# Earlier placement of the last quarter's transposes and gate matmuls within the shared-FFN block stream

A Trainium2 kernel in raw Bass, reviewed for correctness before it was run.

## The reference

~~~python
import numpy as np
import jax
import jax.numpy as jnp
def _softmax(x, axis=-1):
    return jax.nn.softmax(x, axis=axis)
def _gelu(x):
    return jax.nn.gelu(x, approximate=True)
def _silu(x):
    return jax.nn.silu(x)
def _sigmoid(x):
    return jax.nn.sigmoid(x)
def _layernorm(x, axis=-1, eps=1e-05):
    m = jnp.mean(x, axis=axis, keepdims=True)
    v = jnp.var(x, axis=axis, keepdims=True)
    return (x - m) / jnp.sqrt(v + eps)
def _scatter_add(tgt, idx, src, axis=0):
    return tgt.at[idx].add(src)
def _segment_sum(src, seg, n):
    return jax.ops.segment_sum(src, seg, n)
kernel_name = 'mk_adj_ffn_d1_adj_r2_495cfe'
def setup_inputs(seed: int=0):
    np.random.seed(seed)
    _w = jnp.asarray
    def _rec_inputs():
        import jax
        import jax.numpy as jnp
        _gk = jax.random.key(seed)
        x = 4.136e-05 + 0.9999 * jax.random.normal(jax.random.fold_in(_gk, 1), (2048, 256), jnp.float32)
        _a = jax.random.bernoulli(jax.random.fold_in(_gk, 2), 0.00195312, (2048, 2048))
        _a = jnp.logical_or(_a, jnp.swapaxes(_a, -1, -2))
        _af = _a.astype(jnp.float32)
        adj = _af
        return (x, adj)
    x, adj = _rec_inputs()
    def _L0_gnn_setup():
        import jax, jax.numpy as jnp
        import numpy as np
        N = 8192
        D_IN = 256
        D_OUT = 256
        AVG_DEG = 32.0
        key = jax.random.key(seed)
        k1, k2, k3, k4 = jax.random.split(key, 4)
        p = AVG_DEG / N
        adjacency = (jax.random.uniform(k1, (N, N)) < p).astype(jnp.float32)
        adjacency = jnp.maximum(adjacency, adjacency.T)
        node_degree = jnp.sum(adjacency, axis=1, keepdims=True) + 1.0
        x = jax.random.normal(k2, (N, D_IN), dtype=jnp.float32)
        W = jax.random.normal(k3, (D_IN, D_OUT), dtype=jnp.float32) * (1.0 / np.sqrt(D_IN))
        b = jax.random.normal(k4, (D_OUT,), dtype=jnp.float32) * 0.01
        return {'x': x, 'adjacency': adjacency, 'node_degree': node_degree, 'W': W, 'b': b}
    _L0_gnn_all = _L0_gnn_setup()
    _L0_gnn_in = {k: v for k, v in _L0_gnn_all.items() if k in ('W', 'b')}
    del _L0_gnn_all
    def _L0_ffn_setup():
        import jax, jax.numpy as jnp
        import numpy as np
        E = 8
        K = 1
        D = 256
        I = 1024
        B, T = (2, 1024)
        key = jax.random.key(seed)
        ks = jax.random.split(key, 7)
        s = 0.02
        x = jax.random.normal(ks[0], (B, T, D), jnp.float32)
        gate_w = jax.random.normal(ks[1], (E, D), jnp.float32) * s
        w1 = jax.random.normal(ks[2], (E, I, D), jnp.float32) * s
        w2 = jax.random.normal(ks[3], (E, D, I), jnp.float32) * s
        w3 = jax.random.normal(ks[4], (E, I, D), jnp.float32) * s
        sw1 = jax.random.normal(ks[5], (I, D), jnp.float32) * s
        sw2 = jax.random.normal(ks[6], (D, I), jnp.float32) * s
        return {'x': x, 'gate_w': gate_w, 'w1': w1, 'w2': w2, 'w3': w3, 'sw1': sw1, 'sw2': sw2}
    _L0_ffn_all = _L0_ffn_setup()
    _L0_ffn_in = {k: v for k, v in _L0_ffn_all.items() if k in ('gate_w', 'w1', 'w2', 'w3', 'sw1', 'sw2')}
    del _L0_ffn_all
    return {'x': x, 'adj': adj, 'L0_gnn_W': _L0_gnn_in['W'], 'L0_gnn_b': _L0_gnn_in['b'], 'L0_ffn_gate_w': _L0_ffn_in['gate_w'], 'L0_ffn_w1': _L0_ffn_in['w1'], 'L0_ffn_w2': _L0_ffn_in['w2'], 'L0_ffn_w3': _L0_ffn_in['w3'], 'L0_ffn_sw1': _L0_ffn_in['sw1'], 'L0_ffn_sw2': _L0_ffn_in['sw2']}
def reference(x, adj, L0_gnn_W, L0_gnn_b, L0_ffn_gate_w, L0_ffn_w1, L0_ffn_w2, L0_ffn_w3, L0_ffn_sw1, L0_ffn_sw2):
    import jax
    import jax.numpy as jnp
    def _L0_gnn_ref(x, adjacency, node_degree, W, b):
        import jax, jax.numpy as jnp
        import numpy as np
        N = 8192
        D_IN = 256
        D_OUT = 256
        AVG_DEG = 32.0
        n = adjacency.shape[0]
        a_hat = adjacency + jnp.eye(n, dtype=adjacency.dtype)
        dinv = jax.lax.rsqrt(node_degree)
        a_norm = dinv * a_hat * dinv
        pooled = a_norm @ x + x
        return jax.nn.relu(pooled @ W + b)
    def _L0_ffn_ref(x, gate_w, w1, w2, w3, sw1, sw2):
        import jax, jax.numpy as jnp
        import numpy as np
        E = 8
        K = 1
        D = 256
        I = 1024
        B, T = (2, 1024)
        xf = x.reshape(-1, D)
        logits = xf @ gate_w.T
        wts, idx = jax.lax.top_k(logits, K)
        wts = jax.nn.softmax(wts, axis=-1)
        comb = jnp.einsum('nke,nk->ne', jax.nn.one_hot(idx, E, dtype=xf.dtype), wts)
        h = jax.nn.silu(jnp.einsum('nd,eid->nei', xf, w1)) * jnp.einsum('nd,eid->nei', xf, w3)
        y = jnp.einsum('nei,edi->nd', h * comb[:, :, None], w2)
        y = y + jax.nn.gelu(xf @ sw1.T, approximate=False) @ sw2.T
        return y.reshape(x.shape)
    deg = jnp.maximum((adj != 0).astype(jnp.float32).sum(-1), 1.0)
    x = x + _L0_gnn_ref(_layernorm(x, axis=-1), adj, deg[..., None], L0_gnn_W, L0_gnn_b)
    x = x + _L0_ffn_ref(_layernorm(x, axis=-1)[None], L0_ffn_gate_w, L0_ffn_w1, L0_ffn_w2, L0_ffn_w3, L0_ffn_sw1, L0_ffn_sw2)[0]
    return x
_drawn_inputs = setup_inputs
def setup_inputs(seed=0):
    import zlib
    import numpy as np
    out = dict(_drawn_inputs(seed))
    spreads = {}
    factors = {'L0_gnn_b': 8.0}
    for name, (base, spread) in spreads.items():
        noise = np.random.default_rng([zlib.crc32(name.encode()), seed]).standard_normal(out[name].shape)
        drawn = base * np.exp(spread * noise) if base else spread * noise
        out[name] = jnp.asarray(drawn.astype(out[name].dtype))
    for name, factor in factors.items():
        out[name] = (out[name] * factor).astype(out[name].dtype)
    return out
~~~

## The kernel before

This version passed the check below.

Parts that the change does not touch are left out, as marked.

~~~python
from contextlib import ExitStack
import concourse.bass as bass
from concourse import mybir
F32 = mybir.dt.float32
F32R = mybir.dt.float32r
BF16 = mybir.dt.bfloat16
I32 = mybir.dt.int32
U32 = mybir.dt.uint32
ALU = mybir.AluOpType
ACT = mybir.ActivationFunctionType
AX_X = mybir.AxisListType.X
P = 128
BANK = 512
EPS = 1e-5
def gnn_moe(nc, x_in, adj_t, w_in, b_in, gate_t, experts, sw1_t, sw2_t, out):
    N, D = x_in.shape
    E = gate_t.shape[1]
    I = sw1_t.shape[1]
    NT = N // P
    KD = D // P
    NI = I // P
    QT = BANK // P
    NQ = NT // QT
    CJ = 2
    NC = NT // CJ
    RAW = 4
    TURN = NT - 4
    AR = 4
    HALF = 2 * P
    NB = 2 * NQ * NI
    STEPS = NT + E - 1
    WCOL = experts.shape[2]
    W2AT = 2 * KD * I
    EC = 12
    ECW = WCOL // EC
    ER = 4
    EP = [0, W2AT // 4, W2AT, WCOL]
    EUP = W2AT // ECW
    IH = I // BANK
    assert KD == 2 and IH == 2 and NT == NQ * QT and RAW % 2 == 0 and NC % RAW == 0
    ROW = D + 2
    sorted_x = nc.dram_tensor("sorted_x", (STEPS * P, ROW), F32, kind="Internal").ap()
    base = (nc.sbuf_base + 31) // 32 * 32
    top = [base]
    size = {F32: 4, F32R: 4, BF16: 2, I32: 4, U32: 4}
    def place(name, shape, dtype, at=None):
        n = size[dtype]
        for k in shape[1:]:
            n *= k
        n = (n + 31) // 32 * 32
        where = top if at is None else at
        t = nc.alloc_sbuf_tensor_at(name, shape, dtype, offset=where[0])
        where[0] += n
        assert where[0] <= nc.sbuf_usable_end, (name, where[0])
        return t
    resid = place("resid", [P, NT, D], F32)
    y_at = [top[0]]
    rows = place("rows", [P, NT, ROW], F32)
    norm = rows[:, :, 0:D]
    xfT_hi = place("xfT_hi", [P, 2, KD, BANK], F32R)
    xfT_lo = place("xfT_lo", [P, 2, KD, BANK], F32R)
    y_rows = place("y_rows", [P, STEPS, D], F32, y_at)
    assert y_at[0] <= top[0]
    gel = place("gel", [P, 2, HALF], F32)
    gel_hi = place("gel_hi", [P, 2, HALF], F32R)
    gel_lo = place("gel_lo", [P, 2, HALF], F32R)
    xs = place("xs", [P, 2, D], F32)
    xsT_hi = place("xsT_hi", [P, KD, P], F32R)
    xsT_lo = place("xsT_lo", [P, KD, P], F32R)
    ident = place("ident", [P, P], F32)
    ident_r = place("ident_r", [P, P], F32R)
    ones = place("ones", [P, P], BF16)
    before = place("before", [P, P], BF16)
    gate_r = place("gate_r", [P, KD, HALF], F32R)
    gate_raw = place("gate_raw", [P, KD, E], F32)
    e_less = place("e_less", [P, NT, E], F32)
    k128 = place("k128", [P, E, NT], F32)
    s_iota = place("s_iota", [P, STEPS, E], F32)
    upto = place("upto", [P, E, E], F32)
    eps = place("eps", [P, 1], F32)
    stats = place("stats", [P, QT, 6], F32)
    mv = place("mv", [P, QT, 2], F32)
    rstd = place("rstd", [P, QT], F32)
    std = place("std", [P, QT], F32)
    deg = place("deg", [P, QT], F32)
    dinv2 = place("dinv2", [P, QT], F32)
    logit = place("logit", [P, NT, E], F32)
    top1 = place("top1", [P, NT], F32)
    choice = place("choice", [P, NT], F32)
    hot = place("hot", [P, NT, E], F32)
    hot_b = place("hot_b", [P, NT, E], BF16)
    rank = place("rank", [P, NT, E], F32)
    r_a = place("r_a", [P, NT, E], F32)
    scan = place("scan", [P, 2, NT // 2 + NT, E], F32)
    tiles = place("tiles", [P, E], F32)
    ends = place("ends", [P, E], F32)
    ebase = place("ebase", [P, E], F32)
    r_e = place("r_e", [P, E, NT], F32)
    r_s = place("r_s", [P, STEPS, E], F32)
    pos_f = place("pos_f", [P, NT], F32)
    pos = place("pos", [P, NT], U32)
    step_f = place("step_f", [P, STEPS], F32)
    step_chunks = place("step_chunks", [P, STEPS], I32)
    step_i = place("step_i", [P, STEPS], I32)
    step_slot = place("step_slot", [P, STEPS], I32)
    end_i = place("end_i", [P, E], I32)
    table_use = place("table_use", [P, 1], F32)
    wt_e = place("wt_e", [P, STEPS], F32)
    wt_r = place("wt_r", [P, STEPS], F32)
    meta = place("meta", [P, STEPS, 2], F32)
    row_wt = place("row_wt", [P, STEPS], F32)
    row_token = place("row_token", [P, STEPS], U32)
    sw_at = [top[0]]
    sw1_hi = place("sw1_hi", [P, KD, I], F32R)
    sw1_lo = place("sw1_lo", [P, KD, I], F32R)
    sw2_r = place("sw2_r", [P, NI, 2, D], F32R)
    sil = place("sil", [P, I], F32, sw_at)
    hid = place("hid", [P, I], F32, sw_at)
    hidT_hi = place("hidT_hi", [P, NI, P], F32R, sw_at)
    hidT_lo = place("hidT_lo", [P, NI, P], F32R, sw_at)
    assert sw_at[0] <= top[0]
    zero_at = [top[0]]
    eraw = place("eraw", [P, ER, ECW], F32)
    zeros = place("zeros", [P, ROW], F32, zero_at)
    front = [top[0]]
    ering = place("ering", [P, 2, 2, WCOL], F32R)
    zz = place("zz", [P, NT, 2, D], F32R, front)
    araw = place("araw", [P, RAW, CJ, BANK], F32, front)
    a_hi = place("a_hi", [P, AR, BANK], F32R, front)
    a_lo = place("a_lo", [P, AR, BANK], F32R, front)
    sw1_raw = place("sw1_raw", [P, KD, I], F32, front)
    sw2_raw = place("sw2_raw", [P, NI, D], F32, front)
    w_raw = place("w_raw", [P, KD, D], F32, front)
    w_hi = place("w_hi", [P, KD, D], F32R, front)
    w_lo = place("w_lo", [P, KD, D], F32R, front)
    bias = place("bias", [P, D], F32, front)
    agg_at = [front[0]]
    xnT_hi = place("xnT_hi", [P, 2, KD, P], F32R, front)
    xnT_lo = place("xnT_lo", [P, 2, KD, P], F32R, front)
    agg = place("agg", [P, QT, D], F32, agg_at)
    count = place("count", [P, 2, CJ, BANK], BF16, front)
    assert front[0] <= top[0], (front[0], top[0])
    LAST = (NQ - 2) * 2 * NI
    STD_AT, XF_AT, GATE_AT, RANKS_AT = 6, 10, 12, 13
    DVE_AT = 20
    with ExitStack() as ctx:
        bank = [ctx.enter_context(nc.psum_tensor(f"bank{i}", [P, BANK], F32)) for i in range(8)]
        def xf_bank(q, b):
            return bank[(0 if q == NQ - 1 else 4) + b]
        def logit_bank(q, b):
            return bank[(0 if q == NQ - 1 else 6) + b]
        def shared_bank(hq, k):
            return bank[(6 if hq % 2 else 2) + k]
        def sem(name):
            return ctx.enter_context(nc.semaphore(name))
        x_loaded = [sem(f"x_loaded{g}") for g in range(NQ)]
        bias_loaded = sem("bias_loaded")
        w_loaded = sem("w_loaded")
        shared_loaded = sem("shared_loaded")
        gate_loaded = sem("gate_loaded")
        adj_loaded = [sem(f"adj_loaded{r}") for r in range(RAW)]
        pad_zeroed = sem("pad_zeroed")
        consts = sem("consts")
        pool_self = sem("pool_self")
        dve_consts = sem("dve_consts")
        split_hi = sem("split_hi")
        split_lo = sem("split_lo")
        dve_self = sem("dve_self")
        var_ready = sem("var_ready")
        std_ready = sem("std_ready")
        ln_ready = sem("ln_ready")
        xnT_ps = sem("xnT_ps")
        xnT_hi_ok = sem("xnT_hi_ok")
        xnT_lo_ok = sem("xnT_lo_ok")
        z_ps = sem("z_ps")
        z_hi_ok = sem("z_hi_ok")
        z_ok = sem("z_ok")
        z_copied = sem("z_copied")
        bias_added = sem("bias_added")
        adj_hi_ok = sem("adj_hi_ok")
        adj_lo_ok = sem("adj_lo_ok")
        adj_counted = sem("adj_counted")
        agg_tile = sem("agg_tile")
        agg_sum = sem("agg_sum")
        deg_ps = sem("deg_ps")
        dinv_ok = sem("dinv_ok")
        agg_copied = sem("agg_copied")
        agg_free = sem("agg_free")
        xfT_ps = sem("xfT_ps")
        xfT_hi_ok = sem("xfT_hi_ok")
        xfT_lo_ok = sem("xfT_lo_ok")
        logit_ps = sem("logit_ps")
        logit_ok = sem("logit_ok")
        sh_ps = sem("sh_ps")
        sh_gelu = sem("sh_gelu")
        sh_hi = sem("sh_hi")
        sh_lo = sem("sh_lo")
        sh_used = sem("sh_used")
        sh_free = sem("sh_free")
        hot_ok = sem("hot_ok")
        rank_ps = sem("rank_ps")
        routed = sem("routed")
        top1_ok = sem("top1_ok")
        exp_ok = sem("exp_ok")
        scattered = sem("scattered")
        ehi_first = [sem(f"ehi_first{h}") for h in range(3)]
        ehi_loaded = [sem(f"ehi_loaded{h}") for h in range(3)]
        eraw_loaded = [sem(f"eraw_loaded{s}") for s in range(ER)]
        elo_ok = sem("elo_ok")
        xs_loaded = [sem(f"xs_loaded{s}") for s in range(2)]
        xsT_ps = sem("xsT_ps")
        xsT_hi_ok = sem("xsT_hi_ok")
        xsT_lo_ok = sem("xsT_lo_ok")
        up_ps = sem("up_ps")
        silu_ok = sem("silu_ok")
        hid_ok = sem("hid_ok")
        hidT_ps = sem("hidT_ps")
        hidT_hi_ok = sem("hidT_hi_ok")
        hidT_lo_ok = sem("hidT_lo_ok")
        steps_done = sem("steps_done")
        y_copied = sem("y_copied")
        y_ok = sem("y_ok")
        meta_loaded = sem("meta_loaded")
        token_ok = sem("token_ok")
        x2_stored = sem("x2_stored")
        out_stored = sem("out_stored")
        def acc(it):
            return bank[it]
        def two_tiles(xfT, q, b):
            return xfT[:, q % 2, :, b * HALF:(b + 1) * HALF].rearrange("p k (t n) -> p t k n", t=2)
        block = ctx.enter_context(nc.Block())
        @block.sync
        def _(sp):
            def rows_of_x(g):
                sp.dma_start(resid[:, g * QT:(g + 1) * QT, :],
                             x_in[g * QT * P:(g + 1) * QT * P, :].rearrange("(t p) d -> p t d", p=P)
                             ).then_inc(x_loaded[g], 16)
            def chunk(q, c, n):
                if n is not None:
                    sp.wait_ge(adj_lo_ok, (n - RAW + 1) * CJ)
                    sp.wait_ge(adj_counted, (n - RAW + 1) * CJ)
                src = adj_t[c * CJ * P:(c + 1) * CJ * P, bass.ds(q * BANK, BANK)]
                sp.dma_start(araw[:, c % RAW, :, :], src.rearrange("(j p) i -> p j i", p=P)
                             ).then_inc(adj_loaded[c % RAW], 16)
            rows_of_x(0)
            for c in range(NC):
                if c + 1 < NQ:
                    rows_of_x(c + 1)
                chunk(0, c, c if c >= RAW else None)
            with sp.Fori(1, NQ) as q:
                for c in range(NC):
                    chunk(q, c, q * NC + c)
            sp.wait_ge(pad_zeroed, 16)
            for e in range(E):
                for c in range(EC):
                    n = e * EC + c
                    if n >= ER:
                        sp.wait_ge(elo_ok, n - ER + 1)
                    sp.dma_start(eraw[:, c % ER, :], experts[e, :, c * ECW:(c + 1) * ECW]
                                 ).then_inc(eraw_loaded[c % ER], 16)
        @block.gpsimd
        def _(pool):
            selfs = [0]
            def then_wait(ins):
                selfs[0] += 1
                ins.then_inc(pool_self, 1)
                pool.wait_ge(pool_self, selfs[0])
            then_wait(pool.memset(ident[:], 0.0))
            pool.affine_select(out=ident[:], in_=ident[:], compare_op=ALU.not_equal, fill=1.0, base=0,
                               pattern=[[-1, P]], channel_multiplier=1).then_inc(consts, 1)
            then_wait(pool.memset(zeros[:], 0.0))
            pool.memset(zeros[:, D:D + 1], float(2 * NT * P)).then_inc(consts, 1)
            pool.iota(rows[:, :, D:D + 1], pattern=[[P, NT], [0, 1]], base=0, channel_multiplier=1,
                      allow_small_or_imprecise_dtypes=True).then_inc(consts, 1)
            then_wait(pool.memset(ones[:], 1.0))
            pool.affine_select(out=before[:], in_=ones[:], compare_op=ALU.is_gt, fill=0.0, base=0,
                               pattern=[[1, P]], channel_multiplier=-1).then_inc(consts, 1)
            then_wait(pool.memset(upto[:], 1.0))
            pool.affine_select(out=upto[:], in_=upto[:], compare_op=ALU.is_ge, fill=0.0, base=0,
                               pattern=[[1, E], [-1, E]], channel_multiplier=0).then_inc(consts, 1)
            pool.iota(e_less[:], pattern=[[0, NT], [1, E]], base=-E, channel_multiplier=0,
                      allow_small_or_imprecise_dtypes=True).then_inc(consts, 1)
            pool.iota(k128[:], pattern=[[0, E], [P, NT]], base=0, channel_multiplier=0,
                      allow_small_or_imprecise_dtypes=True).then_inc(consts, 1)
            pool.iota(s_iota[:], pattern=[[1, STEPS], [0, E]], base=0, channel_multiplier=0,
                      allow_small_or_imprecise_dtypes=True).then_inc(consts, 1)
            def adj_lows(q, first, last):
                for j in range(first, last):
                    adj_low(j % (RAW * CJ), q * NT + j)
            def adj_low(u, n):
                pool.wait_ge(adj_hi_ok, n + 1)
                pool.tensor_tensor(a_lo[:, u % AR, :], araw[:, u // CJ, u % CJ, :],
                                   a_hi[:, u % AR, :].bitcast(F32), ALU.subtract).then_inc(adj_lo_ok, 1)
            def first_lows():
                pool.wait_ge(bias_loaded, 16)
                for t in range(NT):
                    adj_low(t % (RAW * CJ), t)
                    pool.wait_ge(z_copied, t + 1)
                    pool.tensor_tensor(norm[:, t, :], norm[:, t, :], bias[:], ALU.add).then_inc(bias_added, 1)
            def shared_lows(first, n):
                if n == 0:
                    return
                def one(u, m):
                    pool.wait_ge(sh_hi, m + 1)
                    pool.tensor_tensor(gel_lo[:, u, :], gel[:, u, :], gel_hi[:, u, :].bitcast(F32),
                                       ALU.subtract).then_inc(sh_lo, 1)
                if n == 2:
                    for u in range(2):
                        one(u, first + u)
                else:
                    with pool.Fori(0, n // 2) as m:
                        for u in range(2):
                            one(u, m * 2 + (first + u))
            def expert_high(e, slot, h, loaded=ehi_loaded):
                src = experts[bass.ds(e, 1), :, :].rearrange("a p n -> (a p) n")
                pool.dma_start(ering[:, slot, 0, EP[h]:EP[h + 1]], src[:, EP[h]:EP[h + 1]]
                               ).then_inc(loaded[h], 16)
            def expert(e, slot, last=None):
                if last is not None:
                    pool.wait_ge(xsT_ps, last)
                    expert_high(e, slot, 0)
                    expert_high(e, slot, 1)
                for c in range(EC):
                    if c * ECW == EP[2] // 2 and last is not None:
                        pool.wait_ge(steps_done, last)
                        expert_high(e, slot, 2)
                    if c * ECW in EP:
                        pool.wait_ge(ehi_loaded[EP.index(c * ECW)], e * 16)
                    pool.wait_ge(eraw_loaded[c % ER], (e * (EC // ER) + (c // ER + 1)) * 16)
                    pool.tensor_tensor(ering[:, slot, 1, c * ECW:(c + 1) * ECW], eraw[:, c % ER, :],
                                       ering[:, slot, 0, c * ECW:(c + 1) * ECW].bitcast(F32),
                                       ALU.subtract).then_inc(elo_ok, 1)
            first_lows()
            adj_lows(1, 0, AR)
            for q in range(1, NQ):
                adj_lows(q, AR, NT)
                if q < NQ - 1:
                    shared_lows((q - 1) * 2 * NI, NI)
                    for j in range(AR):
                        adj_lows(q + 1, j, j + 1)
                        shared_lows((q - 1) * 2 * NI + NI + j * NI // AR, NI // AR)
            shared_lows(LAST, 2)
            pool.wait_ge(agg_free, NT)
            for h in range(3):
                expert_high(0, 0, h, ehi_first)
                shared_lows(LAST + 2 + 2 * h, 2)
            shared_lows(LAST + 8, XF_AT - 6)
            pool.wait_ge(ln_ready, 2 * NT)
            for h in range(3):
                expert_high(1, 1, h)
                shared_lows(LAST + XF_AT + 2 + 2 * h, 2)
            shared_lows(LAST + XF_AT + 8, DVE_AT - XF_AT - 8)
            pool.wait_ge(pad_zeroed, 16)
            pool.wait_ge(routed, 2)
# ... lines 355 to 373 left out
        def _(act):
# ... lines 375 to 405 left out
            LATER = (6, 9)
# ... lines 407 to 461 left out
            for q in range(1, NQ):
# ... lines 463 to 476 left out
                if q < NQ - 1:
                    shared_blocks((q - 1) * 2 * NI, NI)
                    for j in range(AR):
                        adj_highs(q + 1, j, j + 1)
                        shared_blocks((q - 1) * 2 * NI + NI + j * NI // AR, NI // AR)
            shared_blocks(LAST, STD_AT)
            stds(2 * NQ - 1)
            shared_blocks(LAST + STD_AT, XF_AT - STD_AT)
            xfT_highs(NQ - 1)
            shared_blocks(LAST + XF_AT, 4 * NI - XF_AT)
            def load_rows(s, u, dep):
                if dep is not None:
# ... lines 489 to 537 left out
        def _(dve):
# ... lines 539 to 708 left out
            ZT = NT // 2
# ... lines 710 to 802 left out
        def _(pe):
# ... lines 804 to 947 left out
            for q in range(1, NQ):
# ... lines 949 to 952 left out
                if q < NQ - 1:
                    shared((q - 1) * 2 * NI, 2 * NI, {1: degrees_read(q)})
            shared(LAST, 4 * NI, {1: degrees_read(NQ - 1), XF_AT: lambda: xf_transposes(NQ - 1), GATE_AT: lambda: gate(NQ - 1),
                                  RANKS_AT: ranks})
            def rows_transpose(u, loads):
                pe.wait_ge(xs_loaded[u], loads * 16)
# ... lines 959 to 1025 left out
def kernel(x, adj, L0_gnn_W, L0_gnn_b, L0_ffn_gate_w, L0_ffn_w1, L0_ffn_w2, L0_ffn_w3, L0_ffn_sw1, L0_ffn_sw2):
# ... lines 1027 to 1047 left out
    args = [nc.dram_tensor(k, v.shape, mybir.dt.from_np(v.dtype), kind="ExternalInput").ap()
            for k, v in arrays.items()]
    out = nc.dram_tensor("out", np.asarray(x).shape, F32, kind="ExternalOutput").ap()
# ... lines 1051 to 1054 left out
~~~

## The change

During the last 32 shared-FFN blocks, the tensor engine also transposes the last quarter's normalised rows and computes its gate logits. The change moves the transposes from block 10 to block 9 and the gate from block 12 to block 11. Routing can then begin sooner while the shared blocks still fill the engines. The other engines take their split points from the same constants, so they follow the move.

~~~diff
--- before.py
+++ after.py
@@ -140,9 +140,9 @@
     agg = place("agg", [P, QT, D], F32, agg_at)
     count = place("count", [P, 2, CJ, BANK], BF16, front)
     assert front[0] <= top[0], (front[0], top[0])
     LAST = (NQ - 2) * 2 * NI
-    STD_AT, XF_AT, GATE_AT, RANKS_AT = 6, 10, 12, 13
+    STD_AT, XF_AT, GATE_AT, RANKS_AT = 6, 9, 11, 13
     DVE_AT = 20
     with ExitStack() as ctx:
         bank = [ctx.enter_context(nc.psum_tensor(f"bank{i}", [P, BANK], F32)) for i in range(8)]
         def xf_bank(q, b):
~~~

## The check

The check is the build for the chip, then a run in the instruction-level simulator with its race detector on. The run must end, and the outputs must be finite and agree with the reference within bounds. The ways it can end:

A. it passes
B. a data race: two accesses to the same memory (SBUF, PSUM or DRAM) that nothing orders, a PSUM bank conflict among them
C. a semaphore race: a wait that different increments can meet, or an increment or clear that is not ordered with a wait and can change what the wait sees
D. deadlock or hang: instructions wait on each other for ever, whether the build finds the cycle, the simulator stops, or the run times out
E. NaN or inf turns up in an output or on the way
F. wrong values: finite, but they differ from the reference by more than the check allows
G. a read of memory that was never written or still holds another tile's data, or an access out of bounds
H. the build refuses the kernel: no space, an operand or instruction that the hardware rules do not allow, or a check of the builder such as low-precision accumulation
I. the chip stops the program with an error

## The review, before the run

**Sizes.** NT=16, NQ=4, NI=8, so `LAST = (NQ - 2) * 2 * NI` = 32 and the tail has 4*NI = 32 blocks, indices 32 to 63. `gel`, `gel_hi` and `gel_lo` have two slots, and block m belongs in slot m % 2.

**Least trusted place: GpSimd's `shared_lows` with the new XF_AT.** Its general branch is `with pool.Fori(0, n // 2) as m:` with two bodies per trip. It is therefore exact only for even n, and slot u matches the block only if `first` is even. No assertion in the visible code guards either condition.

Tail blocks covered by GpSimd, as offsets from LAST:

| call | XF_AT=10 | XF_AT=9 |
|---|---|---|
| `shared_lows(LAST, 2)` | 0–1 | 0–1 |
| three calls around `ehi_first` | 2–7 | 2–7 |
| `shared_lows(LAST + 8, XF_AT - 6)` | n=4: 8–11 | n=3, one trip: 8–9 |
| `LAST + XF_AT + 2 + 2 * h` | 12–17 | 11–16 |
| `DVE_AT - XF_AT - 8` | n=2: 18–19 | n=3, one trip: 17–18 |
| total | 20 | 18 |

Offset 10 is dropped by the floor division. From there `one(0, LAST + 11)` works on slot 0, which belongs to even blocks. The second odd count drops offset 19.

**Does the shift corrupt data first?** `one(0, LAST+11)` waits for `sh_hi` ≥ LAST+12. At that point slot 0 still holds block LAST+10, because its reuse should wait for that block's low part. GpSimd therefore computes the right low part one index late. The later calls do the same, so this reads as a lag rather than a wrong operand or an unordered access.

**Count of `sh_lo`.** The q=1 and q=2 phases give 16 each, so 32. GpSimd then adds 18, reaching 50 instead of 52. `DVE_AT = 20` indicates that VectorE takes over the lows at offset 20. Nobody supplies the two increments for offsets 18 and 19.

TensorE must wait for the 51st low before block LAST+18's down projection. ScalarE cannot refill the two slots for offset 20 before those lows either. VectorE's first low then never comes. GpSimd has already moved on to `pool.wait_ge(routed, 2)` and the expert work, and it never returns to these blocks. The two-slot ring is stuck.

**ScalarE.** `shared_blocks(LAST + STD_AT, XF_AT - STD_AT)` now has n=3, and `shared_blocks(LAST + XF_AT, 4 * NI - XF_AT)` has n=23. The body is not shown. If it pairs blocks as GpSimd does, it performs 6+2+22 = 30 of 32.

ScalarE would then also enter `xfT_highs(NQ - 1)` before gelu of offset 8. TensorE may need that gelu to reach its hook at 9, which would stop the kernel even earlier. If the body handles odd counts, the GpSimd shortfall above is enough alone.

**TensorE hooks.** The dictionary already has odd keys (1 and 13), so 9 and 11 look legal. The keys 1, 9, 11 and 13 stay distinct and ordered.

**PSUM.** For the last quarter `xf_bank` and `logit_bank` both use banks 0 and 1, and `shared_bank` uses 2/3 or 6/7. Moving the hooks by one block does not change these sets.

**Expert loads.** `expert_high(1, 1, h)` still follows `pool.wait_ge(ln_ready, 2 * NT)`. Slot 0 still follows `agg_free`. Both are safe.

**Space, shapes, dtypes.** No allocation or operand changes. The one-trip loops are legal. A hidden evenness assertion would turn this into a build refusal, but the visible helper has none.

**Numerics.** Values would be unchanged if the run ended, but it should not end.

**Chances:** A 0.01, B 0.04, C 0.03, D 0.86, E 0.00, F 0.02, G 0.01, H 0.03, I 0.00.

Forecast: D

## The result

The version deadlocked.

~~~text
DeadlockException: Deadlock detected!
simulate(): machine quiescent with 46 timeline(s) still parked — deadlock:
  core 0 I-1657: parked on SemWait { wait: SyncWait { sync_type: semaphore, id: 145, ant_name: Some("sh_gelu"), wait_mode: sem_ge_reg, wait_value: None, wait_reg: Some("Activation_tmp_1649") }, receive_overhead_ns: 4 }
  core 0 I-2280: parked on SemWait { wait: SyncWait { sync_type: semaphore, id: 142, ant_name: Some("logit_ps"), wait_mode: sem_ge_imm, wait_value: Some(4), wait_reg: None }, receive_overhead_ns: 7 }
  core 0 I-2281: parked on DeviceAcquire { device: Engine { engine: DVE, component: WAIT_STAGE }, role: OTHER, parts: DeviceParts { mask: 65535, mode: 0 } }
  core 0 I-2283: parked on DeviceAcquire { device: Engine { engine: DVE, component: WAIT_STAGE }, role: OTHER, parts: DeviceParts { mask: 65535, mode: 0 } }
  core 0 I-2284: parked on DeviceAcquire { device: Engine { engine: DVE, component: WAIT_STAGE }, role: OTHER, parts: DeviceParts { mask: 65535, mode: 0 } }
  core 0 I-2286: parked on DeviceAcquire { device: Engine { engine: DVE, component: WAIT_STAGE }, role: OTHER, parts: DeviceParts { mask: 65535, mode: 0 } }
  core 0 I-251: parked on SemWait { wait: SyncWait { sync_type: semaphore, id: 166, ant_name: Some("elo_ok"), wait_mode: sem_ge_imm, wait_value: Some(1), wait_reg: None }, receive_overhead_ns: 0 }
  core 0 I-4085: parked on DeviceAcquire { device: Engine { engine: PE, component: WAIT_STAGE }, role: OTHER, parts: DeviceParts { mask: 65535, mode: 0 } }
  core 0 I-4085: parked on SemWait { wait: SyncWait { sync_type: semaphore, id: 147, ant_name: Some("sh_lo"), wait_mode: sem_ge_imm, wait_value: Some(41), wait_reg: None }, receive_overhead_ns: 29 }
  core 0 I-4086: parked on DeviceAcquire { device: Engine { engine: PE, component: WAIT_STAGE }, role: OTHER, parts: DeviceParts { mask: 65535, mode: 0 } }
  core 0 I-4087: parked on DeviceAcquire { device: Engine { engine: PE, component: WAIT_STAGE }, role: OTHER, parts: DeviceParts { mask: 65535, mode: 0 } }
  core 0 I-4088: parked on DeviceAcquire { device: Engine { engine: PE, component: WAIT_STAGE }, role: OTHER, parts: DeviceParts { mask: 65535, mode: 0 } }
  core 0 I-4090: parked on DeviceAcquire { device: Engine { engine: PE, component: WAIT_STAGE }, role: OTHER, parts: DeviceParts { mask: 65535, mode: 0 } }
  core 0 I-4091: parked on DeviceAcquire { device: Engine { engine: PE, component: WAIT_STAGE }, role: OTHER, parts: DeviceParts { mask: 65535, mode: 0 } }
[cut]
~~~

## The repair

A later version passed the same check. Against the failing version:

~~~diff
--- before.py
+++ after.py
@@ -135,19 +135,19 @@
     w_lo = place("w_lo", [P, KD, D], F32R, front)
     bias = place("bias", [P, D], F32, front)
     agg_at = [front[0]]
     xnT_hi = place("xnT_hi", [P, 2, KD, P], F32R, front)
     xnT_lo = place("xnT_lo", [P, 2, KD, P], F32R, front)
     agg = place("agg", [P, QT, D], F32, agg_at)
     count = place("count", [P, 2, CJ, BANK], BF16, front)
     assert front[0] <= top[0], (front[0], top[0])
     LAST = (NQ - 2) * 2 * NI
-    STD_AT, XF_AT, GATE_AT, RANKS_AT = 6, 9, 11, 13
+    STD_AT, XF_AT, GATE_AT, RANKS_AT = 6, 10, 13, 14
     DVE_AT = 20
     with ExitStack() as ctx:
         bank = [ctx.enter_context(nc.psum_tensor(f"bank{i}", [P, BANK], F32)) for i in range(8)]
         def xf_bank(q, b):
             return bank[(0 if q == NQ - 1 else 4) + b]
         def logit_bank(q, b):
             return bank[(0 if q == NQ - 1 else 6) + b]
         def shared_bank(hq, k):
             return bank[(6 if hq % 2 else 2) + k]
~~~

## Why

**Cause.** `STD_AT, XF_AT, GATE_AT, RANKS_AT = 6, 9, 11, 13` makes `XF_AT` odd. That constant also cuts the tail of shared blocks into pieces on ScalarE and GpSimd:

- ScalarE: `shared_blocks(LAST + STD_AT, XF_AT - STD_AT)`, now 3 blocks, then `xfT_highs(NQ - 1)`, then `shared_blocks(LAST + XF_AT, 4 * NI - XF_AT)`, now 23 blocks.
- GpSimd: `shared_lows(LAST + 8, XF_AT - 6)`, now 3, and `shared_lows(LAST + XF_AT + 8, DVE_AT - XF_AT - 8)`, also 3.

The printed GpSimd helper runs `with pool.Fori(0, n // 2) as m:` with two bodies, so a count of 3 gives one trip and two blocks. The body of ScalarE's `shared_blocks` is left out. The message fits it halving its count in the same way.

**Numbers.** `LAST` is 32. With one increment per block, block offset k in the tail needs `sh_lo` at 32 + k + 1. GpSimd's first two blocks and the three pairs of the `ehi_first` loop cover offsets 0 to 7 and bring `sh_lo` to 40. TensorE is parked on `sh_lo` with value 41, which is offset 8.

**Order on each engine.**

1. ScalarE finishes offsets 6 and 7 in its halved call and passes over offset 8. It goes through `xfT_highs` and starts the next call at index LAST + 9 = 41. Its work so far gives `sh_gelu` 40. If a body does the gelu, waits for that gelu and then writes the high part, the first body raises `sh_gelu` to 41 and waits for 42. The listing shows a wait on `sh_gelu` held in an Activation register.
2. GpSimd comes next to `shared_lows(LAST + 8, XF_AT - 6)`. Its first body waits for `sh_hi` ≥ 41, and `sh_hi` stands at 40.
3. TensorE, in `shared(LAST, 4 * NI, ...)`, has used offsets 0 to 7 and waits for the 41st low.

So TensorE waits for GpSimd, GpSimd for ScalarE, and ScalarE for an increment that its own skipped block should have made. The `logit_ps` wait for 4 fits the last quarter's gate, which TensorE has not finished. The `elo_ok` wait for 1 is the sync engine's fifth `eraw` load. Both are consequences.

**Repair.** `XF_AT` = 10 makes the counts 4 and 22 on ScalarE, 4 and 2 on GpSimd. All are even and the pieces join without a gap. This cures the fault for these constants, but the helper still drops the last block of an odd count such as 3.

`GATE_AT` = 13 and `RANKS_AT` = 14 appear, in the printed code, only as keys of TensorE's dictionary. The passing repair has an odd `GATE_AT`, so an odd value there is not in itself a fault. `RANKS_AT` had to leave 13 once the gate took that key. Keeping `XF_AT` at 10 with `GATE_AT` at 11 is the smallest likely repair: not run.

**Not settled.** The body of `shared_blocks` and the producers of `sh_gelu` and `sh_hi` are not printed, so the 41 against 42, `sh_hi` at 40 and ScalarE as its source are a reading. That ScalarE got through `xfT_highs` is likewise inferred from the printed wait. The GpSimd entry is not among the printed lines.

## On a chip

The fault would hang a chip as well: the semaphore waits in the code can never be met, and nothing about them depends on the simulator. The Trainium skill, "Debugging Trainium Hangs", puts an unsatisfiable set of semaphore waits first among kernel-level causes and says that an execute which outlives the runtime's limit is reported as a timeout or as status 1204.

## The review in hindsight

The forecast was right, and the deciding step was to put the new constant into `Fori(0, n // 2)` and see that 3 blocks become one trip of two.

Its main account set the stop too late. It wrote "GpSimd then adds 18, reaching 50 instead of 52" and had TensorE wait for the 51st low. The run stopped at the 41st. That count let GpSimd complete every call, which needs a high part for every offset up to 18, although the review itself suspected ScalarE of skipping blocks.

Its ScalarE paragraph did foresee an earlier stop at offset 8. The mechanism it gave, ScalarE held in `xfT_highs`, is not what the listing shows: the printed Activation wait is on `sh_gelu`. The printed calls were enough to follow the gap one step further. A second call that starts at LAST + 9 after only 40 blocks are done has its index one ahead of its count. The unprinted body kept the exact wait from being read off.

## What to carry to other kernels

When a schedule constant moves, look up every expression that uses it, not only the one it names; here a hook position on TensorE was also a block count on two other engines. Check each derived count against the helper's unroll: `n // 2` trips of two bodies lose a block for an odd n such as 3 without any error at build. When work is cut into pieces by constants, add the pieces up per engine and compare each piece's starting index with the increments made so far. An assertion on evenness in the helper would state the condition; it was not run here.
